# A change to a kernel

A Trainium2 kernel in raw Bass. Each change is traced through the code before it is run; then its result is given, and at the end why.

## The inputs

From the reference program:

~~~python
kernel_name = 'mk_gnn_resnorm_d1_gnn_r32_4e9b6c'
_drawn_inputs = setup_inputs
def setup_inputs(seed: int=0):
    np.random.seed(seed)
    _w = jnp.asarray
    def _rec_inputs():
        import jax
        import jax.numpy as jnp
        _gk = jax.random.key(seed)
        x = -0.000202 + 1 * jax.random.normal(jax.random.fold_in(_gk, 1), (3125, 128), jnp.float32)
        _s = jax.random.randint(jax.random.fold_in(_gk, 2), (25000,), 0, 3125, jnp.int32)
        _d = jax.random.randint(jax.random.fold_in(_gk, 3), (25000,), 0, 3125, jnp.int32)
        _loop = jnp.arange(3125, dtype=jnp.int32)
        src = jnp.concatenate([_s, _d, _loop])
        dst = jnp.concatenate([_d, _s, _loop])
        _o = jnp.argsort(dst, stable=True)
        src = src[_o]
        dst = dst[_o]
        edge_attr_128 = -8.513e-05 + 0.999844 * jax.random.normal(jax.random.fold_in(_gk, 12), (53125, 128), jnp.float32)
        return (x, src, dst, edge_attr_128)
    x, src, dst, edge_attr_128 = _rec_inputs()
    def _L0_gnn_setup():
        import jax, jax.numpy as jnp
        import numpy as np
        N_NODES = 50000
        N_EDGES = 20000
        EMB = 128
        BN_EPS = 1e-05
        key = jax.random.key(seed)
        ks = jax.random.split(key, 8)
        node_feat = jax.random.normal(ks[0], (N_NODES, EMB), dtype=jnp.float32)
        edge_feat = jax.random.normal(ks[1], (N_EDGES, EMB), dtype=jnp.float32)
        src = jax.random.randint(ks[2], (N_EDGES,), 0, N_NODES, dtype=jnp.int64)
        dst = jax.random.randint(ks[3], (N_EDGES,), 0, N_NODES, dtype=jnp.int64)
        eps = jnp.zeros((1,), dtype=jnp.float32)
        W1 = jax.random.normal(ks[4], (EMB, 2 * EMB), dtype=jnp.float32) * (1.0 / np.sqrt(EMB))
        b1 = jnp.zeros((2 * EMB,), dtype=jnp.float32)
        gamma = jnp.ones((2 * EMB,), dtype=jnp.float32)
        beta = jnp.zeros((2 * EMB,), dtype=jnp.float32)
        W2 = jax.random.normal(ks[5], (2 * EMB, EMB), dtype=jnp.float32) * (1.0 / np.sqrt(2 * EMB))
        b2 = jnp.zeros((EMB,), dtype=jnp.float32)
        return {'node_feat': node_feat, 'edge_feat': edge_feat, 'src': src, 'dst': dst, 'eps': eps, 'W1': W1, 'b1': b1, 'gamma': gamma, 'beta': beta, 'W2': W2, 'b2': b2}
    _L0_gnn_all = _L0_gnn_setup()
    _L0_gnn_in = {k: v for k, v in _L0_gnn_all.items() if k in ('eps', 'W1', 'b1', 'gamma', 'beta', 'W2', 'b2')}
    del _L0_gnn_all
    return {'x': x, 'src': src, 'dst': dst, 'edge_attr_128': edge_attr_128, 'L0_gnn_eps': _L0_gnn_in['eps'], 'L0_gnn_W1': _L0_gnn_in['W1'], 'L0_gnn_b1': _L0_gnn_in['b1'], 'L0_gnn_gamma': _L0_gnn_in['gamma'], 'L0_gnn_beta': _L0_gnn_in['beta'], 'L0_gnn_W2': _L0_gnn_in['W2'], 'L0_gnn_b2': _L0_gnn_in['b2']}
def setup_inputs(seed=0):
    import zlib
    import numpy as np
    out = dict(_drawn_inputs(seed))
    spreads = {'L0_gnn_b1': (0.0, 0.1),
     'L0_gnn_gamma': (1.0, 0.2),
     'L0_gnn_beta': (0.0, 0.1),
     'L0_gnn_b2': (0.0, 0.1)}
    factors = {}
    for name, (base, spread) in spreads.items():
        noise = np.random.default_rng([zlib.crc32(name.encode()), seed]).standard_normal(out[name].shape)
        drawn = base * np.exp(spread * noise) if base else spread * noise
        out[name] = jnp.asarray(drawn.astype(out[name].dtype))
    for name, factor in factors.items():
        out[name] = (out[name] * factor).astype(out[name].dtype)
    return out
~~~

## The kernel

This version passes the check below. Parts that the changes do not touch are left out, as marked.

~~~python
from contextlib import ExitStack
import concourse.bass as bass
from concourse import mybir
ALU = mybir.AluOpType
ACT = mybir.ActivationFunctionType
AX_X = mybir.AxisListType.X
F32 = mybir.dt.float32
F16 = mybir.dt.float16
BF16 = mybir.dt.bfloat16
I32 = mybir.dt.int32
U32 = mybir.dt.uint32
P = 128
BANK = 512
LN_EPS = 1e-5
BN_EPS = 1e-5
ROWS = 2
GROUP = P * ROWS
WIN = 20
CHUNK = 3
STEPS_A = 12
ORDER = "CGCGCCGCGCCGCCGG"
LAG = 2
A_C = ORDER.count("C")
A_G = ORDER.count("G")
FILLS = ((3, 6), (6, 9), (9, 12))
B_C = 4
HALF = 4
RING = 4
RING_C = 3
SPARE = 72
PAD = 8192
PARTS = 3
def gnn_layer(nc, x, src, dst, edge, eps, w1, b1, gamma, beta, w2, b2, out):
    N, D = x.shape
    E = src.shape[0]
    H = w1.shape[1]
    HH = H // P
    NT = -(-N // P)
    NL = N - (NT - 1) * P
    NB = -(-N // BANK)
    Q = -(-E // (2 * GROUP))
    QW = 2 * GROUP
    QL = E - (Q - 1) * QW
    G = 2 * Q
    GL = E - (G - 1) * GROUP
    T = G * ROWS
    GC = STEPS_A * A_C
    GF = A_G
    CHUNKS = A_C // CHUNK
    STEP_W = A_C + A_G
    WA = GF
    WB = WA + STEPS_A * STEP_W
    GB = GC + GF + STEPS_A * A_G
    TILES = [-(-NT // (hi - lo)) for lo, hi in FILLS]
    NT_C = max(n * (hi - lo) for n, (lo, hi) in zip(TILES, FILLS))
    STARTS = [0] + [2 * ((lo * A_C * GROUP * N // E - SPARE // 2) // 2) for lo, hi in FILLS]
    CNT = 2 * -(-(-(-(GC - 1) * GROUP * N // E) + SPARE // 2 + WIN) // 2)
    SIZES = [hi - lo for lo, hi in zip(STARTS, STARTS[1:] + [CNT])]
    EARLY = list(range(STARTS[-1] // BANK))
    PLAIN = list(range(-(-CNT // BANK), NB - 1))
    BLOCKS = EARLY + PLAIN + list(range(len(EARLY), PLAIN[0])) + [NB - 1]
    LAST = 3
    KEYS = NT * WIN
    HJ = 2 * ROWS
    assert D == P and H == HH * P and GL > 0 and Q <= P and 4 * Q <= BANK and QW - QL <= GL
    assert A_G < G - GB < 2 * HALF + 2 and KEYS <= BANK and max(SIZES) <= BANK and NT == 4 * (NB - 1) + 1
    assert A_C == CHUNKS * CHUNK and A_C % RING_C == 0 and STEP_W % RING == 0 and HALF < A_G and RING_C < RING
    assert max(TILES) <= STEP_W and FILLS[-1][1] == STEPS_A and NT <= B_C * (G - GB - LAST) + 1
    place_c = [p for p in range(STEP_W) if ORDER[p] == "C"]
    place_g = [p for p in range(STEP_W) if ORDER[p] == "G"]
    def halves(n):
        return (0, HALF), (HALF, n)
    def width(b):
        return min(BANK, N - b * BANK)
    def rows_of(t):
        return NL if t == NT - 1 else P
    x_main = x[0:(NT - 1) * P, :].rearrange("(t p) d -> p t d", p=P)
    out_v = out[0:(NT - 1) * P, :].rearrange("(t p) d -> p t d", p=P)
    with ExitStack() as ctx:
        def sb(name, shape, dt=F32):
            return ctx.enter_context(nc.sbuf_tensor(name, shape, dt))
        def sem(name):
            return ctx.enter_context(nc.semaphore(name))
        big = sb("big", [P, NT_C * CNT // 2])
        at = [0]
        def part(n):
            v = big[:, at[0]:at[0] + n]
            at[0] += n
            assert at[0] <= NT_C * CNT // 2
            return v
        cnt = big[:, :].bitcast(F16).rearrange("p (t n) -> p t n", t=NT_C)
        cnt32 = big[:, :].rearrange("p (t n) -> p t n", t=NT_C)
        hT = part(HH * N).rearrange("p (h n) -> p h n", h=HH)
        oN = part(NT * D).rearrange("p (t d) -> p t d", d=D)
        hit_all = part(NB * BANK).rearrange("p (b n) -> p b n", b=NB)
# ... lines 96 to 100 left out
        T_SET = -(-at[0] // (CNT // 2))
        at[0] = 0
        xN = sb("xN", [P, NT, D])
        xp = sb("xp", [P, NT_C, PARTS, D], BF16)
        aggT = sb("aggT", [P, N + WIN])
        w1_sb = sb("w1_sb", [P, H])
# ... lines 107 to 109 left out
        ones = sb("ones", [P, P])
        zeros = sb("zeros", [P, P])
        diff = sb("diff", [P, P])
        ident = sb("ident", [P, P])
# ... lines 114 to 127 left out
        TESTS = 8 + len(FILLS)
# ... lines 129 to 143 left out
        hit_f = sb("hit_f", [P, A_G, ROWS, WIN])
# ... lines 145 to 162 left out
        ps = ctx.enter_context(nc.psum_tensor("ps", [P, 8, BANK], F32))
        SUMS = RING
# ... lines 165 to 197 left out
        s_hg = sem("s_hg")
# ... lines 199 to 203 left out
        s_ca = sem("s_ca")
        s_agg = sem("s_agg")
        s_blk = sem("s_blk")
        s_ba = sem("s_ba")
# ... lines 208 to 241 left out
        def load_firsts(eng, name, i):
            regs = [eng.alloc_register(f"{name}{n}") for n in range(STEP_W)]
            eng.load(regs, firsts_a[0:1, bass.ds(i * STEP_W, STEP_W)])
            return [nc.snap(r, donate=True, min_val=0, max_val=CNT - WIN if ORDER[(n - LAG) % STEP_W] == "C" else N - 1)
                    for n, r in enumerate(regs)]
        def upper(v):
            return v.bitcast(BF16).rearrange("p (c two) -> p c two", two=2)[:, :, 1]
# ... lines 249 to 256 left out
        def _(sp):
# ... lines 258 to 263 left out
            def chunk(c, a):
                sp.dma_start(ebuf[:, a, :, :], edge_g[:, bass.ds(c * CHUNK, CHUNK), :]).then_inc(s_edge[a], 16)
            def slot(g, k):
                sp.dma_start(egat[:, k, :], edge_g[:, bass.ds(g, 1), :].rearrange("p a c -> p (a c)")
                             ).then_inc(s_eg[k], 16)
# ... lines 269 to 275 left out
                def group(g):
                    sp.dma_start(ebuf[:, 0, 0, :], edge_g[:, g, :]).then_inc(s_ge, 16)
# ... lines 278 to 289 left out
            with sp.Else():
# ... lines 291 to 294 left out
                with sp.Fori(1, STEPS_A) as i:
                    for w in range(STEP_W):
                        if ORDER[w] == "G":
                            k = place_g.index(w)
                            sp.wait_ge(s_win, i * STEP_W + (WA - STEP_W + w + 1))
                            slot(i * A_G + (g0 + k), k)
                        elif place_c.index(w) % CHUNK == CHUNK - 1:
                            a = place_c.index(w) // CHUNK
                            sp.wait_ge(s_win, i * STEP_W + (WA - STEP_W + w + 1))
                            chunk(i * CHUNKS + a, a)
                sp.wait_ge(s_win, WB - STEP_W + place_c[CHUNK - 1] + 1)
                chunk(STEPS_A * CHUNKS, 0)
                for n in range(G - 1 - GB):
                    k = n % A_G
                    sp.wait_ge(s_win, WB - STEP_W + place_g[k] + 1 if n == k else WB + k + 1)
                    slot(GB + n, k)
                k = (G - 1 - GB) % A_G
                sp.wait_ge(s_win, WB + k + 1)
                sp.dma_start(egat[tail_r:tail_r + 1, k, 0:D], tail_1).then_inc(s_tail, 16)
                sp.dma_start(egat[0:tail_r, k, :], tail_v).then_inc(s_tail, 16)
# ... lines 315 to 325 left out
        def _(pool):
            nc.gpsimd.memset(xN[:, NT - 1, :], 0.0).then_inc(s_xz, 1)
            nc.gpsimd.iota(diff[:, :], [[1, P]], base=0, channel_multiplier=-1,
                           allow_small_or_imprecise_dtypes=True).then_inc(s_cst, 1)
            nc.gpsimd.memset(ones[:, :], 1.0).then_inc(s_cst, 1)
            nc.gpsimd.iota(iota_w[:, :, :], [[0, HALF * ROWS], [1, WIN]], base=0, channel_multiplier=0,
                           allow_small_or_imprecise_dtypes=True).then_inc(s_cst, 1)
            nc.gpsimd.iota(iota_k[:, :], [[1, KEYS]], base=0, channel_multiplier=0,
                           allow_small_or_imprecise_dtypes=True).then_inc(s_cst, 1)
            nc.gpsimd.iota(iota_b[:, :], [[1, BANK]], base=0, channel_multiplier=0,
                           allow_small_or_imprecise_dtypes=True).then_inc(s_cst, 1)
            pool.wait_ge(s_flag, 1)
            flag = pool.value_load(wide[0:1, 0:1], min_val=0, max_val=1)
            src_c = srci[:, :, :].rearrange("p q k -> p (q k)")
            def gather(to, ix, op=ALU.bypass):
                pool.sem_inc(s_go, 1)
                return nc.gpsimd.indirect_dma_start(to, None, x[:, :], bass.IndirectOffsetOnAxis(ap=ix, axis=0),
                                                    compute_op=op)
            with pool.If(flag != 0):
                with pool.Fori(0, G) as g:
                    pool.wait_ge(s_gm, g * 2)
                    nc.gpsimd.tensor_copy(idx[:, 0, 0:ROWS], src_c[:, bass.ds(g * ROWS, ROWS)]).then_inc(s_gx, 1)
                    pool.wait_ge(s_gx, g + 1)
                    for j in range(ROWS):
                        gather(grow[:, j, :], idx[:, 0, j:j + 1]).then_inc(s_gg, 16)
                    pool.wait_ge(s_gg, g * 32 + 32)
            with pool.Else():
                def stage(g, a, n, count):
                    nc.gpsimd.tensor_copy(idx[:, a, 0:n * ROWS], src_c[:, bass.ds(g * ROWS, n * ROWS)]).then_inc(s_ix, 1)
                    pool.wait_ge(s_ix, count)
                def rows(a, k, loaded):
                    pool.wait_ge(s_eg[k], loaded)
                    for j in range(ROWS):
                        n = (k - a * HALF) * ROWS + j
                        gather(egat[:, k, j * D:(j + 1) * D], idx[:, a, n:n + 1], ALU.add).then_inc(s_gat[k], 16)
                def landed(k, done):
                    pool.wait_ge(s_gat[k], done * 16 * ROWS)
                for a, (k0, k1) in enumerate(halves(GF)):
                    stage(GC + k0, a, k1 - k0, a + 1)
# ... lines 365 to 388 left out
        def _(act):
# ... lines 390 to 396 left out
            for k, v in enumerate((b1, gamma, beta)):
                act.dma_start(col[:, k, :], v.rearrange("(h p) -> p h", p=P),
                              allow_slow_non_contiguous=True).then_inc(s_w, 16)
            act.wait_ge(s_cst, 2)
            nc.scalar.activation(warm[0:1, 0:1], ones[0:1, 0:1], ACT.Sqrt).then_inc(s_r0, 1)
# ... lines 402 to 405 left out
            act.wait_ge(s_x, 32)
            nc.scalar.activation(xp[:, 0:NT, 0, :], hi_x, ACT.Copy).then_inc(s_xp, 1)
            act.wait_ge(s_e1, 2)
            for b in range(NB):
# ... lines 410 to 412 left out
            act.wait_ge(s_xr, 1)
            nc.scalar.activation(xp[:, 0:NT, 1, :], hi_r, ACT.Copy).then_inc(s_xp, 1)
            act.wait_ge(s_flag, 1)
            flag = act.value_load(wide[0:1, 0:1], min_val=0, max_val=1)
            with act.If(flag == 0):
                def places(c, r, made):
                    for j in range(ROWS):
                        if j == 0:
                            act.wait_ge(s_hl, made)
                        last = nc.scalar.activation(far[:, j, :], iota_k[:, 0:P], ACT.Abs,
                                                    bias=nlo_c[:, bass.ds(c * ROWS + j, 1)])
                    last.then_inc(s_far, 1)
                    act.wait_ge(s_far, made)
                    nc.scalar.activation(hit_l[:, r, :, :], far[:, :, :], ACT.Relu, bias=ones[:, 0:1],
                                         scale=-1.0).then_inc(s_hl, 1)
                def store(i, m, first):
                    act.wait_ge(s_cw, i * A_C + (m + 1 + RING_C))
                    act.wait_ge(s_cc, i * A_C + (m + 1))
                    nc.scalar.activation(cnt[:, 0:NT, bass.ds(first + 1, WIN - 1)],
                                         ps[:, m % RING_C, 0:KEYS].rearrange("p (t n) -> p t n", n=WIN)[:, :, 1:WIN],
                                         ACT.Copy).then_inc(s_cc, 1)
                nlo_c = nlo[:, :, :].rearrange("p q k -> p (q k)")
                act.wait_ge(s_rel, 5)
                for c in range(RING_C - 1):
                    places(c, c, c + 1)
                act.wait_ge(s_fa, STEP_W)
                with act.Fori(0, STEPS_A) as i:
                    firsts = load_firsts(act, "first_act", i)
                    for m in range(A_C):
                        if m >= 1:
                            store(i, m - 1, firsts[place_c[m - 1] + LAG])
                        act.wait_ge(s_cw, i * A_C + (m + RING_C))
                        places(i * A_C + (m + RING_C - 1), (m + RING_C - 1) % RING_C, i * A_C + (m + RING_C))
                    store(i, A_C - 1, firsts[place_c[A_C - 1] + LAG])
            act.wait_ge(s_xp, PARTS)
            for n in range(NB * HH):
                b, h = BLOCKS[n // HH], n % HH
# ... lines 450 to 474 left out
        def _(pe):
            pe.wait_ge(s_cst, 2)
            pe.wait_ge(s_endd, 4)
            nc.tensor.matmul(ps[:, 2, 0:4 * Q], ones[0:Q, :], endd[:, :, :].rearrange("q k r -> q (k r)"),
                             start=True, stop=True).then_inc(s_bc, 1)
            pe.wait_ge(s_id, 1)
            for n, (a, need, count) in enumerate(((srcf, s_src, 1), (dstm, s_q, 2), (keyf, s_q, 3), (lof, s_qs, 3))):
                pe.wait_ge(need, count)
                v = a.rearrange("q (h p j) -> q h j p", h=2, j=ROWS)
                for k in range(HJ):
                    last = nc.tensor.transpose(ps[:, 3 + n, k * Q:(k + 1) * Q], v[:, k // ROWS, k % ROWS, :],
                                               ident[0:Q, 0:Q])
                last.then_inc(s_turn, 1)
            pe.wait_ge(s_w, 112)
            nc.tensor.matmul(ps[:, 7, 0:D + 1], ones[0:1, :], row[0:1, :], start=True, stop=True).then_inc(s_b2e, 1)
            pe.wait_ge(s_x, 32)
            for b in range(NB):
                if b >= 2:
                    pe.wait_ge(s_xs, b - 1)
                for t in range(4 * b, min(4 * b + 4, NT)):
                    r = rows_of(t)
                    k = (t - 4 * b) * P
                    last = nc.tensor.transpose(ps[:, b % 2, k:k + r], xN[0:r, t, :], ident[0:r, 0:r])
                last.then_inc(s_xt, 1)
            pe.wait_ge(s_flag, 1)
            flag = pe.value_load(wide[0:1, 0:1], min_val=0, max_val=1)
# ... lines 501 to 503 left out
            def hidden(n0, n1):
                for n in range(n0, n1):
                    b, h = BLOCKS[n // HH], n % HH
                    pe.wait_ge(s_agg, n // HH + 1)
                    if n >= RING_C:
                        pe.wait_ge(s_hd, n - RING_C + 1)
                    nc.tensor.matmul(ps[:, n % RING_C, 0:width(b)], w1_sb[:, h * P:(h + 1) * P],
                                     aggT[:, b * BANK:b * BANK + width(b)], start=True, stop=True).then_inc(s_h, 1)
            FIRST_H = len(EARLY) * HH
            with pe.If(flag != 0):
                pe.wait_ge(s_cst, 5)
                for b in range(NB):
                    last = nc.tensor.matmul(ps[:, b, :], zeros[:, :], iota_b[:, :], start=True, stop=False,
                                            skip_group_check=True)
                last.then_inc(s_gp, 1)
                with pe.Fori(0, G) as g:
                    for j in range(ROWS):
                        pe.wait_ge(s_gh, g * ROWS + j + 1)
                        for b in range(NB):
                            last = nc.tensor.matmul(ps[:, b, :], msg[:, j, :], hit_all[:, b, :], start=False,
                                                    stop=False, skip_group_check=True)
                        last.then_inc(s_gp, 1)
                for b in range(NB):
                    last = nc.tensor.matmul(ps[:, b, :], zeros[:, :], iota_b[:, :], start=False, stop=True,
                                            skip_group_check=True)
                last.then_inc(s_gp, 1)
                pe.wait_ge(s_agg, NB)
                hidden(0, FIRST_H)
            with pe.Else():
                def edge_parts(v, rows_e, rest, last_part, h, start, stop):
                    for n, e in enumerate((upper(rows_e), upper(rest), last_part)):
                        last = nc.tensor.matmul(v, e, h, start=(start and n == 0), stop=(stop and n == 2))
                    return last
                def gathered(w, bank, k, landed):
                    pe.wait_ge(s_acc, w + 1)
                    pe.wait_ge(s_gat[k], landed)
                    for j in range(ROWS):
                        last = nc.tensor.matmul(ps[:, SUMS + bank, 0:WIN], egat[:, k, j * D:(j + 1) * D],
                                                hit_f[:, k, j, :], start=(j == 0), stop=(j == ROWS - 1))
                    last.then_inc(s_win, 1)
                def multiply(t, f):
                    for n in range(PARTS):
                        nc.tensor.matmul(ps[:, RING_C, 0:SIZES[f]],
                                         xp[:, bass.ds(t, 1), n, :].rearrange("p a d -> p (a d)"),
                                         cnt[:, bass.ds(t, 1), STARTS[f]:STARTS[f] + SIZES[f]].rearrange("p a n -> p (a n)"),
                                         start=False, stop=False, skip_group_check=True)
                def bracket(f, start):
                    return nc.tensor.matmul(ps[:, RING_C, 0:SIZES[f]], zeros[:, :].bitcast(BF16)[:, 0:P],
                                            cnt[:, 0, 0:SIZES[f]], start=start, stop=not start,
                                            skip_group_check=True)
                for k in range(GF):
                    if k % HALF == 0:
                        pe.wait_ge(s_hg, k // HALF + 1)
                    gathered(k, k % RING, k, 16 * ROWS)
                def step_a(i, f=None):
                    for w in range(STEP_W):
                        n = i * STEP_W + (WA + w)
                        bank = (WA + w) % RING
                        if f is not None and w < TILES[f]:
                            multiply(i * TILES[f] + (w - FILLS[f][0] * TILES[f]), f)
                        if ORDER[w] == "G":
                            k = place_g.index(w)
                            if k % HALF == 0:
                                pe.wait_ge(s_hg, i * 2 + (k // HALF + 3))
                            gathered(n, bank, k, i * (16 * ROWS) + 2 * 16 * ROWS)
                            continue
                        m = place_c.index(w)
                        a = m // CHUNK
                        if m % CHUNK == 0:
                            pe.wait_ge(s_hc, i * CHUNKS + (a + 1))
                            pe.wait_ge(s_ec, i * CHUNKS + (a + 1))
                            pe.wait_ge(s_edge[a], i * 16 + 16)
                        pe.wait_ge(s_acc, n + 1)
                        for j in range(ROWS):
                            d = slice(j * D, (j + 1) * D)
                            parts = (upper(ebuf[:, a, m % CHUNK, d]), upper(erest[:, a, m % CHUNK, d]),
                                     elast[:, a, m % CHUNK, d])
                            for q, e in enumerate(parts):
                                last = nc.tensor.matmul(ps[:, SUMS + bank, 0:WIN], e, hit[:, a, (m % CHUNK) * ROWS + j, :],
                                                        start=(j == 0 and q == 0),
                                                        stop=(j == ROWS - 1 and q == PARTS - 1))
                        last.then_inc(s_win, 1)
                        pe.wait_ge(s_hk, i * A_C + (m + 1))
                        pe.wait_ge(s_hl, i * A_C + (m + 2))
                        pe.wait_ge(s_ca, i * A_C + (m + 1))
                        for j in range(ROWS):
                            last = nc.tensor.matmul(ps[:, m % RING_C, 0:KEYS], hit_l[:, m % RING_C, j, :],
                                                    hit_k[:, m % RING_C, j, :], start=(j == 0), stop=(j == ROWS - 1))
                        last.then_inc(s_cw, 1)
                with pe.Fori(0, FILLS[0][0]) as i:
                    step_a(i)
                pe.wait_ge(s_cz, 4)
                pe.wait_ge(s_xp, PARTS)
                for f, (lo, hi) in enumerate(FILLS):
                    pe.wait_ge(s_ca, lo * A_C + RING_C)
                    if f:
                        pe.wait_ge(s_ba, f)
                    bracket(f, True)
                    with pe.Fori(lo, hi) as i:
                        step_a(i, f)
                    bracket(f, False).then_inc(s_blk, 1)
                pe.wait_ge(s_ca, GC + RING_C)
                pe.wait_ge(s_ba, len(FILLS))
                bracket(len(FILLS), True)
                for n in range(G - GB):
                    w = WB + n
                    k = n % A_G
                    for t in range(min(n * B_C, NT), min((n + 1) * B_C, NT)):
                        multiply(t, len(FILLS))
                        if t == NT - 1:
                            bracket(len(FILLS), False).then_inc(s_blk, 1)
                    if n == G - GB - 1:
                        hidden(0, FIRST_H)
                    if k in (0, HALF):
                        pe.wait_ge(s_hg, 2 * STEPS_A + 3 + k // HALF + 2 * (n // A_G))
                    gathered(w, w % RING, k, (2 + STEPS_A + n // A_G) * 16 * ROWS)
            hidden(FIRST_H, NB * HH)
            pe.wait_ge(s_xb, 1)
            for b in range(NB):
                t0, t1 = 4 * b, min(4 * b + 4, NT)
                r = rows_of(t1 - 1)
                if b == 4:
                    pe.wait_ge(s_hd, NB * HH)
                nc.tensor.matmul(ps[0:r, (b + 4) % 8, 0:(t1 - t0) * D], ident[0:r, 0:r],
                                 xN[0:r, t0:t1, :].rearrange("p t d -> p (t d)"), start=True, stop=False,
                                 skip_group_check=True)
            for b in range(NB):
                pe.wait_ge(s_ra, b + 1)
                pe.wait_ge(s_rv, b + 1)
                for t in range(4 * b, min(4 * b + 4, NT)):
                    r = rows_of(t)
                    k = (t - 4 * b) * P
                    for h in range(HH):
                        last = nc.tensor.matmul(ps[0:r, (b + 4) % 8, k:k + D], hT[:, h, t * P:t * P + r], w2_sb[:, h, :],
                                                start=False, stop=(h == HH - 1), skip_group_check=True)
                last.then_inc(s_y, 1)
        @block.vector
        def _(dve):
            nc.vector.memset(srcq[:, :], -1).then_inc(s_pad, 1)
            nc.vector.memset(zeros[:, :], 0.0).then_inc(s_gz, 1)
            dve.wait_ge(s_cst, 1)
            nc.vector.tensor_scalar(ident[:, :], diff[:, :], 0.0, None, ALU.is_equal).then_inc(s_id, 1)
            nc.vector.memset(rel[:, T:T + 2 * HALF], -1.0).then_inc(s_rel, 1)
            nc.vector.memset(epsc[:, 0:1], BN_EPS).then_inc(s_id, 1)
# ... lines 648 to 651 left out
            nc.vector.memset(cnt32[:, NT:NT_C, :], 0.0).then_inc(s_cz, 1)
            nc.vector.memset(xp[:, NT:NT_C, :, :], 0.0).then_inc(s_cz, 1)
            dve.wait_ge(s_idx, 48)
            nc.vector.tensor_copy(dstf, dstq[:, :]).then_inc(s_q, 1)
            dve.wait_ge(s_q, 1)
            dv = dstf.rearrange("q (h c) -> q h c", h=2)
            nc.vector.tensor_reduce(ends[:, 0:2], dv, AX_X, ALU.min).then_inc(s_end, 1)
            nc.vector.tensor_reduce(ends[:, 2:4], dv, AX_X, ALU.max).then_inc(s_end, 1)
            dve.wait_ge(s_end, 2)
            dve.wait_ge(s_id, 4)
# ... lines 662 to 673 left out
            dve.wait_ge(s_low, 5)
            nc.vector.tensor_reduce(most[:, 0:1], gaps[:, 0, :], AX_X, ALU.max).then_inc(s_low, 1)
            nc.vector.tensor_reduce(most[:, 1:2], gaps[:, 0, :], AX_X, ALU.min).then_inc(s_low, 1)
            nc.vector.tensor_reduce(most[:, 2:3], gaps[:, 1, 0:G - 1], AX_X, ALU.min).then_inc(s_low, 1)
            nc.vector.tensor_reduce(most[:, 3:4], gaps[:, 2, 0:G - 1], AX_X, ALU.max).then_inc(s_low, 1)
            dve.wait_ge(s_low, 9)
            end_c = low[:, GC - 1:GC]
            for k, (v, edge_v, op) in enumerate(((most[:, 0:1], WIN, ALU.is_ge), (most[:, 1:2], 1, ALU.is_lt),
# ... lines 682 to 685 left out
                    (low[:, G - LAST:G - LAST + 1], (NB - 1) * BANK, ALU.is_lt),)):
                nc.vector.tensor_scalar(bad[:, k:k + 1], v, float(edge_v), None, op).then_inc(s_bad, 1)
            dve.wait_ge(s_bad, TESTS)
            nc.vector.tensor_reduce(bad[:, TESTS:TESTS + 1], bad[:, 0:TESTS], AX_X, ALU.max).then_inc(s_bad, 1)
            dve.wait_ge(s_bad, TESTS + 1)
            nc.vector.tensor_copy(wide[:, :], bad[:, TESTS:TESTS + 1]).then_inc(s_bad, 1)
# ... lines 692 to 698 left out
            nc.vector.scalar_tensor_tensor(out=dstm, in0=dstm, scalar=float(-PAD), in1=dstf,
                                           op0=ALU.mult, op1=ALU.add).then_inc(s_q, 1)
            nc.vector.tensor_scalar(hiq, srcq[:, :], 7, None, ALU.arith_shift_right).then_inc(s_qs, 1)
            nc.vector.tensor_scalar(loq, srcq[:, :], P - 1, None, ALU.bitwise_and).then_inc(s_qs, 1)
            dve.wait_ge(s_qs, 2)
            dve.wait_ge(s_q, 2)
# ... lines 705 to 725 left out
            dve.wait_ge(s_e1, 1)
            nc.vector.tensor_scalar(b2e[:, D:D + 1], b2e[:, D:D + 1], 1.0, None, ALU.add).then_inc(s_e1, 1)
            dve.wait_ge(s_x, 32)
            nc.vector.tensor_tensor(xr, xN[:, :, :], hi_x, ALU.subtract).then_inc(s_xr, 1)
            dve.wait_ge(s_xr, 1)
            nc.vector.tensor_tensor(xp[:, 0:NT, 2, :], xr, hi_r, ALU.subtract).then_inc(s_xp, 1)
            dve.wait_ge(s_xs, NB)
            dve.wait_ge(s_rel, 5)
            dve.wait_ge(s_cst, 5)
            flag = dve.value_load(wide[0:1, 0:1], min_val=0, max_val=1)
            with dve.If(flag != 0):
                dc = dcol[:, :, :].rearrange("p q k -> p (q k)")
                with dve.Fori(0, G) as g:
                    dve.wait_ge(s_ge, g * 16 + 16)
                    dve.wait_ge(s_gg, g * 32 + 32)
                    for j in range(ROWS):
# ... lines 742 to 747 left out
                        dve.wait_ge(s_gm, g * ROWS + (j + 1))
                        last.then_inc(s_gh, 1)
                dve.wait_ge(s_gp, G * ROWS + 2)
                for b in range(NB):
                    v = aggT[:, b * BANK:b * BANK + width(b)]
                    nc.vector.tensor_tensor(v, v, ps[:, b, 0:width(b)], ALU.add).then_inc(s_agg, 1)
            with dve.Else():
                def hits(g, to, n):
                    r = rel[:, bass.ds(g * ROWS, n * ROWS)]
                    return nc.vector.tensor_tensor(to, iota_w[:, 0:n * ROWS, :],
                                                   r.unsqueeze(2).to_broadcast([P, n * ROWS, WIN]), ALU.is_equal)
                def hits_c(c, a):
                    hits(c * CHUNK, hit[:, a, :, :], CHUNK).then_inc(s_hc, 1)
                def hits_g(g, half, n):
                    k0, k1 = halves(n)[half]
                    hits(g + k0, hit_f[:, k0:k1, :, :].rearrange("p k j n -> p (k j) n"), k1 - k0).then_inc(s_hg, 1)
                def hits_k(c, r):
                    for j in range(ROWS):
                        last = nc.vector.tensor_scalar(hit_k[:, r, j, :], iota_k[:, :], key[:, bass.ds(c * ROWS + j, 1)],
                                                       None, ALU.is_equal)
                    last.then_inc(s_hk, 1)
                def flat(v):
                    return v.rearrange("p k d -> p (k d)")
                def rest_c(a, landed):
                    dve.wait_ge(s_edge[a], landed)
                    e = flat(ebuf[:, a, :, :])
                    nc.vector.tensor_tensor(flat(erest[:, a, :, :]), e, upper(e), ALU.subtract).then_inc(s_er, 1)
                def last_c(a, made):
                    e = flat(erest[:, a, :, :])
                    dve.wait_ge(s_er, made)
                    nc.vector.tensor_tensor(flat(elast[:, a, :, :]), e, upper(e), ALU.subtract).then_inc(s_ec, 1)
                def add_to(first, w, bank):
                    dve.wait_ge(s_win, w + 1)
                    dve.wait_ge(s_acc, w + RING)
                    v = aggT[:, bass.ds(first, WIN)]
                    nc.vector.tensor_tensor(v, v, ps[:, SUMS + bank, 0:WIN], ALU.add).then_inc(s_acc, 1)
                def add_window(w, bank, g):
                    add_to(dve.value_load(lowi[0:1, bass.ds(g, 1)], min_val=0, max_val=N - 1), w, bank)
                def add_first(c, r, first):
                    dve.wait_ge(s_cc, c + 2)
                    v = cnt[:, 0:NT, bass.ds(first, 1)]
                    nc.vector.tensor_tensor(v, v, ps[:, r, 0:KEYS].rearrange("p (t n) -> p t n", n=WIN)[:, :, 0:1],
                                            ALU.add).then_inc(s_ca, 1)
                g0 = GC + GF
                nc.vector.memset(tick[:, 1:2], 0.0).then_inc(s_acc, RING)
                for half in range(2):
                    hits_g(GC, half, GF)
                rows_a = firsts_a[:, :].rearrange("p (i w) -> p i w", w=STEP_W)
                for w in range(STEP_W):
                    if ORDER[w] == "C":
                        m = place_c.index(w)
                        to, of = rows_a[:, 0:STEPS_A, w + LAG], lowi[0:1, 0:GC].rearrange("p (i m) -> p i m", m=A_C)[:, :, m]
                    elif w < STEP_W - LAG:
                        k = place_g.index(w)
                        to, of = rows_a[:, 0:STEPS_A, w + LAG], lowi[0:1, g0:GB].rearrange("p (i k) -> p i k", k=A_G)[:, :, k]
                    else:
                        k = place_g.index(w)
                        to = rows_a[:, :, w + LAG - STEP_W]
                        of = lowi[0:1, GC:GB].rearrange("p (i k) -> p i k", k=A_G)[:, :, k]
                    nc.vector.tensor_copy(to, of).then_inc(s_fa, 1)
                for k in range(HALF):
                    add_window(k, k % RING, GC + k)
                rest_c(0, 16)
                hits_c(0, 0)
                last_c(0, 1)
                hits_g(g0, 0, A_G)
                dve.wait_ge(s_fa, STEP_W)
                nc.vector.memset(tick[:, 3:4], 0.0).then_inc(s_cc, 1)
                nc.vector.memset(tick[:, 0:1], 0.0).then_inc(s_hl, 1)
                for c in range(2):
                    hits_k(c, c)
                dve.wait_ge(s_xp, PARTS)
                nc.vector.memset(cnt32[:, 0:T_SET, 0:1], 0.0).then_inc(s_ca, RING_C)
                nc.vector.memset(cnt32[:, 0:T_SET, (CNT - SPARE) // 2:CNT // 2], 0.0).then_inc(s_cw, RING_C)
                for k in range(HALF, GF - LAG):
                    add_window(k, k % RING, GC + k)
                def add_block(f, done):
                    dve.wait_ge(s_blk, f + 1)
                    dve.wait_ge(s_acc, done)
                    v = aggT[:, STARTS[f]:STARTS[f] + SIZES[f]]
                    nc.vector.tensor_tensor(v, v, ps[:, RING_C, 0:SIZES[f]], ALU.add).then_inc(s_ba, 1)
                def step_a(i, name):
                    firsts = load_firsts(dve, name, i)
                    for w in range(STEP_W):
                        if ORDER[w] == "C":
                            m = place_c.index(w)
                            dve.wait_ge(s_cw, i * A_C + (m + RING_C))
                            hits_k(i * A_C + (m + 2), (m + 2) % RING_C)
                        add_to(firsts[w], i * STEP_W + (WA + w - LAG), (WA + w - LAG) % RING)
                        if w == LAG:
                            hits_g(i * A_G + g0, 1, A_G)
                        if ORDER[w] == "G":
                            k = place_g.index(w)
                            if k == HALF:
                                hits_g(i * A_G + (g0 + A_G), 0, A_G)
                            if w >= STEP_W - LAG:
                                m = A_C + w - STEP_W
                                add_first(i * A_C + m, m % RING_C, firsts[place_c[m] + LAG])
                            continue
                        if m >= LAG:
                            add_first(i * A_C + (m - LAG), (m - LAG) % RING_C, firsts[place_c[m - LAG] + LAG])
                        a = m // CHUNK + 1
                        c = i * CHUNKS + a
                        if m % CHUNK == 0:
                            rest_c(a % CHUNKS, i * 16 + 16 * (1 + a // CHUNKS))
                        if m % CHUNK == 1:
                            last_c(a % CHUNKS, c + 1)
                            hits_c(c, a % CHUNKS)
                steps = [0] + [hi for lo, hi in FILLS]
                for f in range(len(FILLS)):
                    with dve.Fori(steps[f], steps[f + 1]) as i:
                        step_a(i, f"first_dve{f}")
                    add_block(f, steps[f + 1] * STEP_W + WA - LAG + RING)
                hits_g(GB, 1, A_G)
                dve.wait_ge(s_ba, len(FILLS))
                nc.vector.memset(tick[:, 3:4], 0.0).then_inc(s_agg, len(EARLY))
                for w in range(WB - LAG, G):
                    g = GB + w - WB
                    if w == G - LAST:
                        dve.wait_ge(s_acc, w + RING)
                        nc.vector.memset(tick[:, 2:3], 0.0).then_inc(s_agg, len(PLAIN))
                    if w == G - 1:
                        add_block(len(FILLS), w + RING)
                        dve.wait_ge(s_ba, len(FILLS) + 1)
                        nc.vector.memset(tick[:, 0:1], 0.0).then_inc(s_agg, NB - 1 - len(EARLY) - len(PLAIN))
                    add_window(w, w % RING, g)
                    if w == WB + G - GB - A_G - 1:
                        hits(GB + A_G, hit_f[:, 0:G - GB - A_G, :, :].rearrange("p k j n -> p (k j) n"),
                             G - GB - A_G).then_inc(s_hg, 1)
                dve.wait_ge(s_acc, G + RING)
                nc.vector.memset(tick[:, 1:2], 0.0).then_inc(s_agg, 1)
            for n in range(NB * HH):
                b, h = BLOCKS[n // HH], n % HH
                dve.wait_ge(s_hd, n + 1)
                nc.vector.bn_stats(bst[:, h, b, :], hT[:, h, b * BANK:b * BANK + width(b)]).then_inc(s_bst, 1)
            dve.wait_ge(s_bst, NB * HH)
            for h in range(HH):
                nc.vector.bn_aggr(bag[:, h, :], bst[:, h, :, :].rearrange("p b s -> p (b s)")).then_inc(s_bn, 1)
            dve.wait_ge(s_sd, 1)
            nc.vector.reciprocal(rsd[:, :], sd[:, :]).then_inc(s_sc, 1)
            dve.wait_ge(s_sc, 1)
            nc.vector.tensor_tensor(scl[:, :], rsd[:, :], col[:, 1, :], ALU.mult).then_inc(s_sc, 1)
            dve.wait_ge(s_sc, 2)
            nc.vector.tensor_tensor(ms[:, :], bag[:, :, 0], scl[:, :], ALU.mult).then_inc(s_sc, 1)
            dve.wait_ge(s_sc, 3)
            nc.vector.tensor_tensor(sft[:, :], col[:, 2, :], ms[:, :], ALU.subtract).then_inc(s_sc, 1)
            dve.wait_ge(s_sc, 4)
            for b in range(NB):
# ... lines 896 to 900 left out
                dve.wait_ge(s_rt, b + 1)
                nc.vector.tensor_scalar(hb, r, 0.0, None, ALU.max).then_inc(s_rv, 1)
            for b in range(NB + 1):
                if b < NB:
                    t0, t1 = 4 * b, min(4 * b + 4, NT)
                    r = rows_of(t1 - 1)
                    dve.wait_ge(s_y, b + 1)
# ... lines 908 to 921 left out
_INS = ["x", "src", "dst", "edge_attr_128", "L0_gnn_eps", "L0_gnn_W1", "L0_gnn_b1", "L0_gnn_gamma",
        "L0_gnn_beta", "L0_gnn_W2", "L0_gnn_b2"]
def kernel(**inputs):
# ... lines 925 to 930 left out
    for name in _INS:
        a = _np.ascontiguousarray(inputs[name])
        arrays[f"in_{name}_dram"] = a
        args.append(nc.dram_tensor(f"in_{name}_dram", a.shape, _mybir.dt.from_np(a.dtype), kind="ExternalInput").ap())
    out = nc.dram_tensor("out_0_dram", tuple(inputs["x"].shape), _mybir.dt.float32, kind="ExternalOutput").ap()
# ... lines 936 to 939 left out
~~~

## The check

Each version is built for the chip and then run in the instruction-level simulator with its race detector on. The run must end, and the outputs must be finite and agree with the reference within bounds. A version can fail by a data race, a semaphore race, a deadlock, NaN or inf, wrong values, a read of memory that it has not written, or a refusal by the build. The simulator fills memory that was never written with NaN and refuses most reads of bytes that still belong to an earlier tile.

## Change 1, to the kernel above

~~~diff
--- before.py
+++ after.py
@@ -65,7 +65,7 @@
     assert D == P and H == HH * P and GL > 0 and Q <= P and 4 * Q <= BANK and QW - QL <= GL
     assert A_G < G - GB < 2 * HALF + 2 and KEYS <= BANK and max(SIZES) <= BANK and NT == 4 * (NB - 1) + 1
     assert A_C == CHUNKS * CHUNK and A_C % RING_C == 0 and STEP_W % RING == 0 and HALF < A_G and RING_C < RING
-    assert max(TILES) <= STEP_W and FILLS[-1][1] == STEPS_A and NT <= B_C * (G - GB - LAST) + 1
+    assert max(TILES) <= STEP_W and FILLS[-1][1] == STEPS_A and NT <= B_C * (G - GB - 1)
     place_c = [p for p in range(STEP_W) if ORDER[p] == "C"]
     place_g = [p for p in range(STEP_W) if ORDER[p] == "G"]
     def halves(n):
@@ -541,26 +541,32 @@
                         last = nc.tensor.matmul(ps[:, SUMS + bank, 0:WIN], egat[:, k, j * D:(j + 1) * D],
                                                 hit_f[:, k, j, :], start=(j == 0), stop=(j == ROWS - 1))
                     last.then_inc(s_win, 1)
-                def multiply(t, f):
+                def multiply(t, f, first=False, done=False):
                     for n in range(PARTS):
-                        nc.tensor.matmul(ps[:, RING_C, 0:SIZES[f]],
-                                         xp[:, bass.ds(t, 1), n, :].rearrange("p a d -> p (a d)"),
-                                         cnt[:, bass.ds(t, 1), STARTS[f]:STARTS[f] + SIZES[f]].rearrange("p a n -> p (a n)"),
-                                         start=False, stop=False, skip_group_check=True)
-                def bracket(f, start):
-                    return nc.tensor.matmul(ps[:, RING_C, 0:SIZES[f]], zeros[:, :].bitcast(BF16)[:, 0:P],
-                                            cnt[:, 0, 0:SIZES[f]], start=start, stop=not start,
-                                            skip_group_check=True)
+                        last = nc.tensor.matmul(ps[:, RING_C, 0:SIZES[f]],
+                                                xp[:, bass.ds(t, 1), n, :].rearrange("p a d -> p (a d)"),
+                                                cnt[:, bass.ds(t, 1), STARTS[f]:STARTS[f] + SIZES[f]
+                                                    ].rearrange("p a n -> p (a n)"),
+                                                start=(first and n == 0), stop=(done and n == PARTS - 1),
+                                                skip_group_check=True)
+                    if done:
+                        last.then_inc(s_blk, 1)
                 for k in range(GF):
                     if k % HALF == 0:
                         pe.wait_ge(s_hg, k // HALF + 1)
                     gathered(k, k % RING, k, 16 * ROWS)
-                def step_a(i, f=None):
+                def step_a(i, f=None, first=False):
                     for w in range(STEP_W):
                         n = i * STEP_W + (WA + w)
                         bank = (WA + w) % RING
-                        if f is not None and w < TILES[f]:
-                            multiply(i * TILES[f] + (w - FILLS[f][0] * TILES[f]), f)
+                        t = -1 if f is None else w - STEP_W + TILES[f] if first else w
+                        if first and t == 0:
+                            pe.wait_ge(s_ca, i * A_C + RING_C)
+                            if f:
+                                pe.wait_ge(s_ba, f)
+                        if f is not None and 0 <= t < TILES[f]:
+                            multiply(i * TILES[f] + (t - FILLS[f][0] * TILES[f]), f, first and t == 0,
+                                     t == TILES[f] - 1)
                         if ORDER[w] == "G":
                             k = place_g.index(w)
                             if k % HALF == 0:
@@ -595,23 +601,18 @@
                 pe.wait_ge(s_cz, 4)
                 pe.wait_ge(s_xp, PARTS)
                 for f, (lo, hi) in enumerate(FILLS):
-                    pe.wait_ge(s_ca, lo * A_C + RING_C)
-                    if f:
-                        pe.wait_ge(s_ba, f)
-                    bracket(f, True)
-                    with pe.Fori(lo, hi) as i:
+                    step_a(lo, f, True)
+                    with pe.Fori(lo + 1, hi) as i:
                         step_a(i, f)
-                    bracket(f, False).then_inc(s_blk, 1)
-                pe.wait_ge(s_ca, GC + RING_C)
-                pe.wait_ge(s_ba, len(FILLS))
-                bracket(len(FILLS), True)
                 for n in range(G - GB):
                     w = WB + n
                     k = n % A_G
-                    for t in range(min(n * B_C, NT), min((n + 1) * B_C, NT)):
-                        multiply(t, len(FILLS))
-                        if t == NT - 1:
-                            bracket(len(FILLS), False).then_inc(s_blk, 1)
+                    if n == 1:
+                        pe.wait_ge(s_ca, GC + RING_C)
+                        pe.wait_ge(s_ba, len(FILLS))
+                    if n > 0:
+                        for t in range(min((n - 1) * B_C, NT), min(n * B_C, NT)):
+                            multiply(t, len(FILLS), t == 0, t == NT - 1)
                     if n == G - GB - 1:
                         hidden(0, FIRST_H)
                     if k in (0, HALF):
@@ -822,7 +823,7 @@
                 for k in range(HALF, GF - LAG):
                     add_window(k, k % RING, GC + k)
                 def add_block(f, done):
-                    dve.wait_ge(s_blk, f + 1)
+                    dve.wait_ge(s_blk, sum(hi - lo for lo, hi in FILLS[:f + 1]) + f // len(FILLS))
                     dve.wait_ge(s_acc, done)
                     v = aggT[:, STARTS[f]:STARTS[f] + SIZES[f]]
                     nc.vector.tensor_tensor(v, v, ps[:, RING_C, 0:SIZES[f]], ALU.add).then_inc(s_ba, 1)
~~~

### Trace

1. Hunks in order.
   - Hunk 1: the build-time assert on `NT` now uses `B_C * (G - GB - 1)`.
   - Hunk 2: `multiply` gains `first` and `done` (start/stop flags on PSUM bank 3, increment of `s_blk`). `bracket` goes. `step_a` on the tensor queue gains `first`, a tile index `t`, and moved waits on `s_ca` and `s_ba`.
   - Hunk 3: each fill becomes one straight-line step `step_a(lo, f, True)` plus `Fori(lo + 1, hi)`. In the tail the waits move to `n == 1` and the tiles move one trip later.
   - Hunk 4: the `s_blk` threshold in the vector queue's `add_block`.

2. Numbers. N=3125 and E=53125 give NT=25, NL=53, NB=7, Q=104, G=208. ORDER has C at 0,2,4,5,7,9,10,12,13 and G at 1,3,6,8,11,14,15, so A_C=9, A_G=7, STEP_W=16. GC=108, GF=WA=7, WB=199, GB=199, G-GB=9. TILES=[9,9,9] and NT_C=27. STARTS=[0,370,776,1182], CNT=1668, SIZES=[370,406,406,486]. The new assert reads 25 <= 4*8=32 and holds.

3. Does every tile get multiplied once per fill? In the first step `t = w - 16 + 9`, so w=7..15 gives t=0..8, and w<7 gives negative t, rejected by `0 <= t`. The index is `i*9 + (t - lo*9)`: at i=lo it is 0..8. In the loop t=w, so i=lo+1 gives 9..17 and i=lo+2 gives 18..26 at w=0..8. Tiles 25 and 26 are the padding, zeroed by the memsets of `cnt32[:, NT:NT_C, :]` and `xp[:, NT:NT_C, :, :]`; `pe.wait_ge(s_cz, 4)` still stands before the fills. In the tail, n=1 takes 0..3, n=6 takes 20..23, n=7 takes 24, and n=8 takes `min(28,25)..min(32,25)`, which is empty. Coverage is complete.

4. Does bank 3 begin each fill clean without `bracket(f, True)`? `start=(first and n == 0)` is true only for tile 0, part 0, over `0:SIZES[f]` and 128 output partitions. As the Trainium skill's PSUM page states, a first matmul clears the bits of the whole bank over the quadrants written and overwrites. Every column read later, `0:SIZES[f]`, is therefore overwritten, and later parts add. In the loop `first` is False, so no second start occurs; in the tail only t==0 starts. The removed brackets contributed only zeros.

5. `stop` is now set at the end of each of three steps, and the next step continues with `start=False`. Could that reset the sum? The same page says the last flag has no effect on hardware and that accumulation follows the bits, which stay set. `skip_group_check=True` is kept on these matmuls. The sum continues across the stop.

6. `s_blk` counts. `done` is `t == TILES[f] - 1` = 8: once in the first step (w=15) and once in each loop trip (w=8), three per fill. In the tail it happens once, at t=24. Thresholds: f=0 gives 3, f=1 gives 6, f=2 gives 9, and f=3 gives 9 + 3//3 = 10. The increment rides on part n=2 of the last tile, and matmuls complete in program order. When the count reaches 3, fill 0 has landed in full. Only the tensor queue increments it in the printed code. Omitted scalar-engine lines after `BLOCKS[n // HH]` could contain a wait on it; that is not visible, and no printed line outside `add_block` waits on it.

7. Can the tensor engine overwrite bank 3 while `add_block(f-1)` reads it? At t==0 of the first step the code executes `pe.wait_ge(s_ba, f)`, and `add_block` increments `s_ba` on its read. For f=1 (step 6), w=7 waits for s_ba>=1 before the first start. Steps w=0..6 of that step touch banks 4..7 and 0..2 only. Between s_blk=3 and that wait no bank 3 write exists: fill 0 ends at step 5, w=8. The interval is clear.

8. Are the counts in `cnt` final at the moved wait? It is `s_ca >= i*9 + 3` with i=lo: 3 from the memset plus nine `add_first` per earlier step. For lo=3 that is 30. Each `add_first` waited for `s_cc`, so the scalar store is covered too. The wait is later than before but precedes the first read. Writers in step 3 and after start near column 406, while fill 0 reads 0..369; the column tests that guard this boundary are partly left out, but neither reads nor writers gained columns or moved before the same threshold.

9. Deadlock around the moved waits? At step lo, w=6, window n=lo*16+13 already needs `s_acc >= n+1`, meaning windows up to lo*16+9 were added, which the vector queue does at w=4 of its own step lo. It has therefore already left step lo-1 and `add_block(f-1)`, so both waits at w=7 are met. In the other direction, `add_block(0)` waits for s_blk=3, reached at step 5, w=8 on the tensor queue, while the vector queue's step 5 already needs window 5*16+20, issued at w=13 of step 5. No cycle closes.

10. Tail. At n=0 the tensor queue needs s_hg=27 (2+1+24, the last at step 11) and s_acc>=200 (windows to 195; the vector queue reaches 196 in step 11). At n=1 it waits for s_ca>=111, all step 11 additions, and s_ba>=3, from `add_block(2)`, which needs s_blk=9 at step 11, w=8. The vector queue's windows 197 and 198 come from step 11, and 199 from n=0, so it does not block. At w=207 `add_block(3)` needs s_blk=10, given at n=7 before `gathered(206)`, and s_acc=211, windows to 206. At n=8 `hidden(0, 4)` needs s_agg>=2, already given by the memset after `add_block(2)`, and s_hd from the scalar engine; window 207 follows. None depends on `add_block(3)`.

11. The last multiply moved from n=6 to n=7. Does something overwrite `cnt` meanwhile? `hT` aliases the same `big` bytes, 6250 words, tiles 0..7. Its writers follow `s_h` in the scheme of `hidden`, whose first matmul is issued at n=8, after tile 24 in program order. Matmuls start and complete in order, so any `s_h` increment follows those reads. `oN` is later still. The scalar lines that write `hT` are left out, but the printed handshake is `s_h`/`s_hd`, and `hidden` itself did not move. That aliasing remains ordered.

12. Legality. `step_a(lo, f, True)` passes a Python int, so `bass.ds(t, 1)` receives an int, as the tail's `multiply(t, len(FILLS))` does. Waits with int thresholds are ordinary. Operand types, shapes and output widths (at most 486 columns, one bank) are unchanged. `first and t == 0` never meets a register: t comes from static w. `bracket` has no remaining call.

13. Weighing. Tile coverage, start flag, `s_blk` totals 3/6/9/10, bank 3 reuse and the aliasing all close. The riskiest new access is the first start on bank 3 in the middle of step lo, closed by `pe.wait_ge(s_ba, f)` and `pe.wait_ge(s_ca, i * A_C + RING_C)` just before it. The remaining doubts are an unseen `s_blk` wait and the mid-sum `stop`. The forecast is that the version passes.

Verdict before the run: it passes the check (chance of passing: 90 in 100).

### Result

The version failed with a data race.

~~~text
RaceCondition: Single-core race (core 0)
WRITE(hit_f) without proper synchronization with prior op READ(hit_f) which is PE instruction #1329, but this WRITE is only synchronized with PE instructions through #1328.
Prior Instruction I-3395 :  PE Matmult wait:S[s_gat5]>=R[PE_tmp_3006] out=[dt.float32@ps_set+2560:[[4096, 128], [1, 20]]] in=[dt.float32@hit_f_set+200:[[280, 128], [1, 20]], dt.float32@egat_set+1280:[[1792, 128], [1, 128]]] start_tensor_calc=True stop_tensor_calc=False tile_size=(128, 128) tile_position=(0, 0) 
Current Instruction I-5304 : DVE TensorTensor out=[dt.float32@hit_f_set+160:[[280, 128], [1, 120]]] in=[dt.float32@iota_w_set:[[160, 128], [1, 120]], dt.float32@rel_set+406:[[424, 128], [1, 6], [0, 20]]] op=AluOpType.is_equal  update:S[s_hg]++1
~~~

## Trying a fix

The current instruction writes 120 elements at `hit_f_set+160` from `rel_set+406`: it is `hits_g(GB, 1, A_G)`, slots 4 to 6, group 203. The prior one, PE #1329, reads `hit_f_set+200` and `egat_set+1280` into bank 5: `gathered` for k=5, w=14 of step 11, window 197. Formerly `add_block(2)` waited for the closing `bracket`, behind all of step 11. The new `done` increment makes `s_blk` 9 at w=8. The vector queue's last `add_to` in step 11 waits only for window 196, so windows 197 and 198 (k=5, 6) may still read `hit_f`. The repair must order both reads before this write. A wait for `s_win` at `WB`, 199, does so and keeps the early `s_blk`. In-loop and tail `hit_f` writes already follow their slots' windows.

~~~diff
--- before.py
+++ after.py
@@ -860,4 +860,5 @@
                         step_a(i, f"first_dve{f}")
                     add_block(f, steps[f + 1] * STEP_W + WA - LAG + RING)
+                dve.wait_ge(s_win, WB)
                 hits_g(GB, 1, A_G)
                 dve.wait_ge(s_ba, len(FILLS))
~~~

Windows 0 to 198 give exactly 199 increments of `s_win`, each on a window's last matmul, so the wait covers both remaining reads. Window 198 needs `s_acc` at 199, and the vector queue has already passed 201, so no cycle arises. The tensor queue needs the overwritten slots again at n=4, when `s_hg` must be 28. A second order once supplied by the closing bracket could still be missing in left-out lines, but none shows in the printed ones. Chance of passing: 91 in 100.

The patched version passed the check.

The run confirms that waiting for `s_win` at `WB` closes the reported race, and the check found no second fault; it was not run on a chip. The wait cures the fault and leaves the earlier `s_blk` and `add_block(2)` in place. It gives up an overlap: the hits write, the release of the `EARLY` blocks and the add of window 197 now also wait for window 198. Placing `hits_g(GB, 1, A_G)` after the add of window 198 in the tail would also order the write, without holding back those two.

## Why change 1 failed

As the Trainium skill's architecture page states, engines are ordered only by semaphores. Before the change, `bracket(f, False)` raised `s_blk` after the whole `Fori`, so the wait in `add_block(2)` also guarded the `hit_f` slots rewritten next. On a chip a late gather could leave PE reading new hits, so wrong sums are possible (not run).

The trace in hindsight. Step 6 counted `s_blk` rightly, and its sentence "When the count reaches 3, fill 0 has landed in full." is true. Its gap is an omission: it treated `s_blk` as a guard for bank 3 only. The old increment followed every matmul of the fill's steps, so it also released `hit_f` slots.

Step 10 came nearest. It counted `s_hg` to 27 and stopped before `hits_g(GB, 1, A_G)`, the 28th increment. It also had the deciding number, "the vector queue reaches 196 in step 11". Its phrase "windows 197 and 198 come from step 11" holds for the tensor queue, but the vector queue adds them in `for w in range(WB - LAG, G)`, after that call.

Setting the 196 beside the reads of `hit_f[:, k, j, :]` at places 14 and 15 would have shown the gap. In the loop the same rewrite sits at `w == LAG`, after both late windows are added. The patch puts the write after the reads of both windows, though still before their adds.

Step 13 misplaced the risk: it named the first start on bank 3, which its waits cover, and not the earlier `s_blk`.

To carry over. When a change raises a semaphore earlier, list every read, write and increment that the waiting engine issues after that wait. Check each against the accesses that the old, later increment used to cover and the new one does not, not only in the buffer that the semaphore is named for. A conflicting pair between two engines is safe only if another wait or a barrier still orders it.
